# A change to a kernel

A Trainium2 kernel in raw Bass. Each change is traced through the code before it is run; then its result is given, and at the end why.

## The inputs

From the reference program:

~~~python
kernel_name = 'mk_adj_preln_d2_adj_r2_7ee320'
~~~

The reference program's inputs, by name, type and shape:

~~~text
x: float32 [8192, 128]
adj: float32 [8192, 8192]
L0_gnn_W: float32 [128, 128]
L0_gnn_b: float32 [128]
L1_gnn_gcn_w: float32 [128, 128]
L1_gnn_gcn_b: float32 [128]
L1_gnn_ln_g: float32 [128]
L1_gnn_ln_b: float32 [128]
L1_gnn_w_in: float32 [128, 512]
L1_gnn_conv_w: float32 [256, 4]
L1_gnn_conv_b: float32 [256]
L1_gnn_w_xp: float32 [256, 40]
L1_gnn_w_dt: float32 [8, 256]
L1_gnn_b_dt: float32 [256]
L1_gnn_A_log: float32 [256, 16]
L1_gnn_D_skip: float32 [256]
L1_gnn_w_out: float32 [256, 128]
~~~

## The kernel

This version passes the check below. Parts that the changes do not touch are left out, as marked.

~~~python
from contextlib import ExitStack
import concourse.bass as bass
from concourse import mybir
P = 128
N = 8192
F = 128
DI = 256
DS = 16
RANK = 8
HALVES = DI // P
# ... lines 11 to 25 stand in the diff
KP = 3 * NBC
KD = KP + RANK
CONV = 4
# ... lines 29 to 35 stand in the diff
def pass_a_order(i):
    lower, upper = list(range(BPS * i)), list(range(BPS * (i + 1), NB))
    total, products = len(lower) + len(upper), len(lower)
    return [(lower if (n + 1) * products // total > n * products // total else upper).pop(0) for n in range(total)]
# ... lines 40 to 45 stand in the diff
    loads += [("C", i, s) for i in range(NS) for s in range(BPS * (i + 1))]
    load_at = {key: q for q, key in enumerate(loads)}
    adds_at, blocks_at = {}, {}
    adds = blocks = 0
    for i in range(NS):
        for n, s in enumerate(pass_a_order(i)):
            adds += n > 0
            adds_at[load_at["A", i, s]] = adds + (n == 0)
            if s < BPS * i:
                blocks += 1
                blocks_at[load_at["A", i, s]] = blocks
# ... lines 57 to 76 stand in the diff
        if n == 5 and 0 <= k - 1 < NCH:
# ... lines 78 to 82 left out
    misc_at = {key: m for m, key in enumerate(misc)}
    with ExitStack() as ctx:
        def sb(name, shape, dt=F32):
            return ctx.enter_context(nc.sbuf_tensor(name, shape, dt))
        def sem(name):
            return ctx.enter_context(nc.semaphore(name))
        ring = sb("ring", [P, RING, BLOCK])
# ... lines 90 to 103 stand in the diff
        top[0] = after_xs
        s0 = work(STRIP)
        pre = work(STRIP)
        x1 = [work(STRIP) for _ in range(2)]
        l1_stage = work(STRIP)
        top[0] = 0
        def work2(*dims):
            size = 1
            for d in dims:
                size *= d
            v = work(size)
# ... lines 115 to 122 stand in the diff
        cv = work2(HALVES, T)
        u = [work2(HALVES, T) for _ in range(2)]
        sz = [work2(HALVES, T) for _ in range(2)]
        bcv = work2(T)
        dt = [work2(HALVES, T) for _ in range(2)]
        w = [work2(HALVES, T) for _ in range(2)]
# ... lines 129 to 135 stand in the diff
        ident = sb("ident", [P, P])
        pick = sb("pick", [KP, NBC], BF16)
        ones = sb("ones", [P, 1])
        w0t_sb = sb("w0t_sb", [P, F])
        b0_sb = sb("b0_sb", [P, F])
        gw_sb = sb("gw_sb", [P, F])
        gb_sb = sb("gb_sb", [P, F])
        ln_sb = sb("ln_sb", [P, 2])
        w_in_sb = sb("w_in_sb", [P, 2 * DI])
        conv_sb = sb("conv_sb", [P, HALVES, CONV])
        cols_sb = sb("cols_sb", [P, 3, HALVES])
# ... lines 147 to 151 left out
        dcol = sb("dcol", [P, N // P])
# ... lines 153 to 158 left out
        ps = ctx.enter_context(nc.psum_tensor("ps", [P, 8, MM], F32))
        acc0 = [ps[:, 0:2, :], ps[:, 2:4, :]]
        ps_deg = ps[:, 4, 0:TPS]
        acc1 = ps[:, 4:6, :]
        ps_w = ps[:, 6:8, :]
# ... lines 164 to 171 stand in the diff
        xs_in = [sem(f"xs_in{i}") for i in range(2)]
# ... lines 173 to 176 left out
        blocks_done = sem("blocks_done")
        diag_done = sem("diag_done")
# ... lines 179 to 182 left out
        normed = sem("normed")
        h0_ready = sem("h0_ready")
        part_ready = sem("part_ready")
        layer0_sum = sem("layer0_sum")
        s0_ready = sem("s0_ready")
        w_done = sem("w_done")
        x1_ready = sem("x1_ready")
# ... lines 190 to 199 stand in the diff
        sz_ready = sem("sz_ready")
        parts_ready = sem("parts_ready")
        ex_ready = sem("ex_ready")
        w1_ready = sem("w1_ready")
# ... lines 204 to 211 stand in the diff
        state_saved = sem("state_saved")
        mult_done = sem("mult_done")
# ... lines 214 to 222 left out
        def tile_of(h, t):
            return h[:, t * F:(t + 1) * F]
        def rows(v, n):
# ... lines 226 to 233 stand in the diff
            (ln_sb[:, 0:1], ln_g), (ln_sb[:, 1:2], ln_b), (w_in_sb[:, :], w_in),
# ... lines 235 to 240 left out
        def _(sp):
            def load(q):
                _, i, s = loads[q]
                old = q - RING
                if old >= 0:
                    if old in adds_at:
# ... lines 247 to 252 stand in the diff
                for s in pass_a_order(i):
                    load(load_at["A", i, s])
                for b in range(BPS):
                    if i:
                        sp.wait_ge(adds_done, adds_per_strip * i)
# ... lines 258 to 266 stand in the diff
            nc.gpsimd.memset(minus_half[:, :], -0.5).then_inc(consts_done, 1)
# ... lines 268 to 278 left out
            for g in range(FIRST_SLOT, LAST_SLOT):
# ... lines 280 to 282 left out
                if 0 <= k < NCH:
                    buf = hs[g % HSB]
# ... lines 285 to 292 stand in the diff
                        even = hs[(g - 1) % HSB]
                        nc.gpsimd.tensor_tensor(even, even, buf, ALU.add).then_inc(pair_done, 1)
        @block.vector
        def _(dve):
            steps = [0]
            def step(ins):
                steps[0] += 1
                ins.then_inc(dve_step, 1)
                dve.wait_ge(dve_step, steps[0])
            powers = [0]
            def norm_stats(tiles):
                n = len(tiles)
                for t, v in enumerate(tiles):
                    ins = nc.vector.bn_stats(stats[:, t, :], v)
                step(ins)
                for t in range(n):
                    ins = nc.vector.bn_aggr(mv[:, t, :], stats[:, t, :])
                step(ins)
                powers[0] += 1
                nc.vector.tensor_scalar(base[:, 0:n], mv[:, 0:n, 1], LN_EPS, None, ALU.add).then_inc(base_ready, 1)
            def norm_bias(n):
                dve.wait_ge(pow_done, powers[0])
                nc.vector.scalar_tensor_tensor(nmr[:, 0:n], mv[:, 0:n, 0], -1.0, rstd[:, 0:n],
                                               ALU.mult, ALU.mult).then_inc(norm_ready, 1)
# ... lines 317 to 325 left out
            for i in range(NS):
                order = [("ring", load_at["A", i, s]) for s in pass_a_order(i)] + [("diag", b) for b in range(BPS)]
                def arrived(where):
                    kind, q = where
                    if kind == "ring":
                        dve.wait_ge(ring_in[q % RING], 16 * (q // RING + 1))
                        return ring[:, q % RING, :]
                    dve.wait_ge(diag_in[q], 16 * (i + 1))
                    return diag[:, q, :]
# ... lines 335 to 355 left out
                nc.vector.tensor_copy(deg, rstd[:, :]).then_inc(norm_ready, 1)
                dve.wait_ge(norm_ready, powers[0])
# ... lines 358 to 389 stand in the diff
                    dve.wait_ge(b_ready, g + 1)
# ... lines 391 to 396 left out
                    if k:
                        dve.wait_ge(state_saved, g - DS + 1)
                    if g // 2 >= HSB // 2:
                        dve.wait_ge(nsum_done, g // 2 - HSB // 2 + 1)
# ... lines 401 to 415 stand in the diff
                        dve.wait_ge(misc_full, misc_at["out", qk - 1] + 1)
                    for h in range(HALVES):
                        ins = nc.vector.scalar_tensor_tensor(yg[:, h, :], u[qk % 2][:, h, :], cols_sb[:, 2, h:h + 1],
                                                             y_ps[:, h, :], ALU.mult, ALU.add)
                    ins.then_inc(y_free, 1)
                    dve.wait_ge(y_free, qk + 1)
                    nc.vector.tensor_tensor(yg, yg, sz[qk % 2], ALU.mult).then_inc(yg_ready, 1)
                if n == 4 and pk < NCH:
# ... lines 424 to 432 stand in the diff
                if n == 5 and pk < NCH:
                    norm_bias(CT)
# ... lines 435 to 442 stand in the diff
                    if pk:
# ... lines 444 to 451 left out
                    for tap in range(1, CONV):
                        ins = nc.vector.scalar_tensor_tensor(acc, xc[:, 1 + tap:1 + tap + T],
# ... lines 454 to 457 left out
                if n == 12 and pk < NCH:
# ... lines 459 to 464 stand in the diff
                    step(ins)
                    third = slice(2 * NBC, 3 * NBC)
                    step(nc.vector.tensor_tensor(bcv[third, :], bcv[third, :], pb[third, :], ALU.subtract))
                    nc.vector.tensor_copy(pb[third, :], bcv[third, :]).then_inc(parts_ready, 1)
# ... lines 469 to 482 left out
        def _(pe):
            def arrived(q):
                pe.wait_ge(ring_in[q % RING], 16 * (q // RING + 1))
                return ring[:, q % RING, :]
            def product(acc, h, s, blk, start, stop, todo=None):
                for a in range(JT):
                    for c in range(STRIP // MM):
                        last = nc.tensor.matmul(acc[:, c, :], tile_of(h, JT * s + a),
                                                blk[:, a * STRIP + c * MM:a * STRIP + (c + 1) * MM],
# ... lines 492 to 507 stand in the diff
                for t in range(TPS):
                    for a in range(JT):
                        last = nc.tensor.matmul(ps_deg[:, t:t + 1],
# ... lines 511 to 526 stand in the diff
                    src = s0
                for t in range(TPS):
                    last = nc.tensor.matmul(ps_w[:, t // CT, t % CT * F:(t % CT + 1) * F],
                                            src[:, t * P:(t + 1) * P], w0t_sb[:, :], start=True, stop=True)
# ... lines 531 to 566 stand in the diff
                    q = load_at["C", i, s]
                    blk = arrived(q) if (a, c) == (0, 0) else ring[:, q % RING, :]
                    if (s, a, c) == (0, 0, 0):
                        pe.wait_ge(normed, NORM_C)
# ... lines 571 to 575 left out
                    if (a, c) == (JT - 1, STRIP // MM - 1):
# ... lines 577 to 584 stand in the diff
                pk, qk = k + 1, k - 1
                if 0 <= g + 1 < NCH * DS:
# ... lines 587 to 589 left out
                        pe.wait_ge(dbu_done, g)
# ... lines 591 to 600 stand in the diff
                    first = G % (DS // 2) == 0
                    if first and G:
                        pe.wait_ge(y_free, G // (DS // 2))
# ... lines 604 to 608 left out
                    last.then_inc(nsum_done, 1)
# ... lines 610 to 624 stand in the diff
                                                    wo_sb[:, h, :], start=h == 0, stop=h == HALVES - 1)
                    last.then_inc(misc_full, 1)
# ... lines 627 to 645 stand in the diff
                        last.then_inc(misc_full, 1)
# ... lines 647 to 653 stand in the diff
        @block.scalar
        def _(act):
            for dst, src in weight_loads:
                act.dma_start(dst, src).then_inc(weights_in, 16)
            def load_xs(n, i):
                act.dma_start(xs[n % 2], x[:, i * STRIP:(i + 1) * STRIP]).then_inc(xs_in[n % 2], 16)
            def normalise(src, dst, n, func):
                for t in range(n):
                    last = nc.scalar.activation(dst[t], src[t], func, bias=nmr[:, t:t + 1], scale=rstd[:, t:t + 1])
                last.then_inc(normed, 1)
            load_xs(0, 0)
            load_xs(1, 1)
            act.wait_ge(weights_in, 16 * n_weights)
# ... lines 667 to 673 stand in the diff
                          [tile_of(h0, i * TPS + t) for t in range(TPS)], TPS, ACT.Relu)
                act.wait_ge(normed, i + 1)
                m = i + 2
                load_xs(m, m if m < NS else 2 * NS - 1 - m)
# ... lines 678 to 691 stand in the diff
                normalise([tile_of(x1[n % 2], t) for t in range(TPS)],
                          [tile_of(h1, i * TPS + t) for t in range(TPS)], TPS, ACT.Relu)
# ... lines 694 to 701 stand in the diff
                act.wait_ge(x1_out[b], 16 * NS // 2)
            act.wait_ge(l1_out, 16 * (NS - 1))
            act.wait_ge(w_done, NS)
            act.wait_ge(normed, NORM_C)
            for g in range(FIRST_SLOT, LAST_SLOT):
                k, n = divmod(g, DS)
# ... lines 708 to 717 stand in the diff
                        act.wait_ge(scan_done, 2 * g)
                    for h in range(HALVES):
# ... lines 720 to 764 stand in the diff
                        act.wait_ge(act_step, pk + 1)
                        nc.scalar.activation(ex, ex, ACT.Exp, scale=-1.0).then_inc(ex_ready, 1)
                    if n == 13:
# ... lines 768 to 774 stand in the diff
# ... lines 775 to 814 left out
~~~

## The check

Each version is built for the chip and then run in the instruction-level simulator with its race detector on. The run must end, and the outputs must be finite and agree with the reference within bounds. A version can fail by a data race, a semaphore race, a deadlock, NaN or inf, wrong values, a read of memory that it has not written, or a refusal by the build. The simulator fills memory that was never written with NaN and refuses most reads of bytes that still belong to an earlier tile.

## Change 1, to the kernel above

~~~diff
--- before.py
+++ after.py
@@ -11,15 +11,16 @@
 STRIP = 1024
 NS = N // STRIP
 TPS = STRIP // P
-BJ = 512
+BJ = 256
 JT = BJ // P
 NB = N // BJ
 BPS = STRIP // BJ
 BLOCK = JT * STRIP
 MM = 512
-RING = 4
+RING = 7
 T = 512
 NCH = N // T
+ARENA = 26 * STRIP
 CPS = STRIP // T
 CT = T // P
 NBC = 2 * DS
@@ -29,7 +30,9 @@
 LN_EPS = 1e-5
 DEG_EPS = 1e-9
 HSB = 4
+AHEAD = 4
 F32 = mybir.dt.float32
+F32R = mybir.dt.float32r
 BF16 = mybir.dt.bfloat16
 ALU = mybir.AluOpType
 ACT = mybir.ActivationFunctionType
@@ -40,6 +43,8 @@
 def build(nc, adj, x, w0t, b0, gcn_w, gcn_b, ln_g, ln_b, w_in, conv_w, conv_b, w_x, w_dt, b_dt, a_log, d_skip,
           w_out, ident_in, out):
     x1_dram = nc.dram_tensor("x1_scratch", (P, N // P * F), F32, kind="Internal").ap()
+    lower0_dram = nc.dram_tensor("lower0_scratch", (P, N), F32, kind="Internal").ap()
+    c_dram = nc.dram_tensor("c_scratch", (NCH, DS * T), F32, kind="Internal").ap()
     upper1_dram = nc.dram_tensor("upper1_scratch", (P, N), F32, kind="Internal").ap()
     loads = [("A", i, s) for i in range(NS) for s in pass_a_order(i)]
     loads += [("B", i, s) for i in reversed(range(NS)) for s in reversed(range(BPS * (i + 1), NB))]
@@ -57,20 +62,32 @@
         adds += BPS
     adds_per_strip = NB - 1
     assert adds == NS * adds_per_strip
+    pieces_at = {}
+    pieces = 0
     for q, (phase, _, _) in enumerate(loads):
-        if phase != "A":
+        if phase == "B":
+            pieces += JT
+            pieces_at[q] = pieces
+        if phase == "C":
             blocks += 1
             blocks_at[q] = blocks
     FIRST_SLOT, LAST_SLOT = -DS, NCH * DS + 8
-    products = {g: [] for g in range(FIRST_SLOT - 1, LAST_SLOT)}
-    for i in range(NS):
-        mms = [(i, s, a, h) for s in range(BPS * (i + 1)) for a in range(JT) for h in range(STRIP // MM)]
-        if i == 0:
-            products[FIRST_SLOT - 1] += mms
-            continue
-        start, end = DS * (CPS * i - 3) + 4, DS * (CPS * i - 1) + 2
-        for n, mm in enumerate(mms):
-            products[start + n * (end - start) // len(mms)].append(mm)
+    slots = list(range(FIRST_SLOT - 1, LAST_SLOT))
+    products = {g: [] for g in slots}
+    mms = [[(i, s, a, c) for s in range(BPS * (i + 1)) for a in range(JT) for c in range(STRIP // MM)]
+           for i in range(NS)]
+    products[FIRST_SLOT - 1] = mms[0]
+    handover = {0: FIRST_SLOT + 2}
+    start, end = FIRST_SLOT + 2, DS * (CPS * (NS - 1) - 1) + 2
+    total, n = sum(len(m) for m in mms[1:]), 0
+    for i in range(1, NS):
+        for mm in mms[i]:
+            products[max(start + n * (end - start) // total, handover[i - 1])].append(mm)
+            n += 1
+        handover[i] = min(start + n * (end - start) // total + 1, end)
+        assert handover[i] <= DS * (CPS * i - 1) + 2
+        assert i < 2 or handover[i] > DS * (CPS * (i - 1) - 2) + 4
+    block_end = {load_at["C", i, s]: g for g in slots for i, s, _, _ in products[g]}
     misc = []
     for g in range(FIRST_SLOT, LAST_SLOT):
         k, n = divmod(g, DS)
@@ -90,14 +107,18 @@
         diag_h1 = sb("diag_h1", [P, BPS * BLOCK])
         diag = diag_h1[:, :].rearrange("p (b c) -> p b c", b=BPS)
         h1 = diag_h1[:, 0:N]
-        arena = sb("arena", [P, 3 * N])
+        arena_offset = nc.sbuf_base
+        arena = sb("arena", [P, ARENA])
         h0 = arena[:, 0:N]
-        part = arena[:, N:2 * N]
-        top = [2 * N]
+        adj_parts = nc.alloc_sbuf_tensor_at("adj_parts", [P, 2, 2, STRIP], F32R, offset=arena_offset + 4 * N)
+        h_parts = nc.alloc_sbuf_tensor_at("h_parts", [P, 2, 2, 2, JT * F], F32R,
+                                          offset=arena_offset + 4 * (N + 4 * STRIP))
+        top = [N + 4 * STRIP + 8 * JT * F]
         def work(cols):
             top[0] += cols
-            assert top[0] <= 3 * N
+            assert top[0] <= ARENA
             return arena[:, top[0] - cols:top[0]]
+        l0_sums = [work(STRIP) for _ in range(2)]
         xs = [work(STRIP) for _ in range(2)]
         after_xs = top[0]
         rowacc = work(BLOCK)
@@ -115,8 +136,7 @@
             if len(dims) == 2:
                 v = v.rearrange("p (a b) -> p a b", a=dims[0])
             return v
-        s1 = work2(STRIP)
-        l1_part = s1
+        s1 = [work2(STRIP) for _ in range(2)]
         gbuf = work2(CT, F)
         h_t = work2(T)
         xcp = [work2(HALVES, T + CONV) for _ in range(2)]
@@ -129,7 +149,7 @@
         da = [work2(HALVES, T) for _ in range(2)]
         dbu = work2(HALVES, T)
         hs = [work2(HALVES, T) for _ in range(HSB)]
-        csb = [work2(T) for _ in range(2)]
+        csb = [work2(2, T) for _ in range(2)]
         yg = work2(HALVES, T)
         x1t = [work2(CT, F) for _ in range(2)]
         parts = [sb(f"parts{i}", [KP, T], BF16) for i in range(2)]
@@ -164,8 +184,7 @@
         acc_c = ps[:, 2:4, :]
         y_ps = ps[:, 0:2, :]
         b_ps = [ps[:, 4, :], ps[:, 5, :]]
-        c_ps = ps[:, 6, :]
-        m_ps = ps[:, 7, :]
+        misc_ps = [ps[:, 6, :], ps[:, 7, :]]
         weights_in = sem("weights_in")
         ring_in = [sem(f"ring_in{i}") for i in range(RING)]
         diag_in = [sem(f"diag_in{i}") for i in range(BPS)]
@@ -190,10 +209,17 @@
         x1_out = [sem(f"x1_out{i}") for i in range(2)]
         l1_staged = sem("l1_staged")
         l1_out = sem("l1_out")
-        l1_back = sem("l1_back")
+        l1_back = [sem(f"l1_back{i}") for i in range(2)]
+        l0_out = [sem(f"l0_out{i}") for i in range(2)]
+        l0_back = [sem(f"l0_back{i}") for i in range(2)]
+        hi_ready = sem("hi_ready")
+        lo_ready = sem("lo_ready")
+        h_hi_ready = sem("h_hi_ready")
+        h_lo_ready = sem("h_lo_ready")
+        pieces_done = sem("pieces_done")
         s1_ready = sem("s1_ready")
         misc_full = sem("misc_full")
-        misc_free = sem("misc_free")
+        misc_free = [sem(f"misc_free{i}") for i in range(2)]
         act_step = sem("act_step")
         conv_done = sem("conv_done")
         u_ready = sem("u_ready")
@@ -204,8 +230,8 @@
         log_ready = sem("log_ready")
         dt_ready = sem("dt_ready")
         b_ready = sem("b_ready")
-        c_ready = sem("c_ready")
-        c_copied = sem("c_copied")
+        c_out = sem("c_out")
+        c_in = [sem(f"c_in{i}") for i in range(2)]
         da_ready = sem("da_ready")
         dbu_done = sem("dbu_done")
         scan_done = sem("scan_done")
@@ -226,8 +252,11 @@
             return v.rearrange("p (t f) -> p t f", t=n)
         def halves(v):
             return v.rearrange("p (h c) -> p h c", c=MM)
+        def misc_of(kind, k):
+            return misc_ps[misc_at[kind, k] % 2]
         def evacuated(eng, kind, k):
-            eng.wait_ge(misc_free, misc_at[kind, k] + 1)
+            m = misc_at[kind, k]
+            eng.wait_ge(misc_free[m % 2], m // 2 + 1)
         weight_loads = [
             (ident[:, :], ident_in), (w0t_sb[:, :], w0t), (b0_sb[:, :], b0.to_broadcast([P, F])),
             (gw_sb[:, :], gcn_w), (gb_sb[:, :], gcn_b.to_broadcast([P, F])),
@@ -247,6 +276,8 @@
                         sp.wait_ge(adds_done, adds_at[old])
                     if old in blocks_at:
                         sp.wait_ge(blocks_done, blocks_at[old])
+                    if old in pieces_at:
+                        sp.wait_ge(lo_ready, pieces_at[old])
                     sp.wait_ge(ring_in[q % RING], 16 * (q // RING))
                 sp.dma_start(ring[:, q % RING, :], adj[s, i]).then_inc(ring_in[q % RING], 16)
             for i in range(NS):
@@ -258,9 +289,24 @@
                         sp.wait_ge(diag_done, i)
                         sp.wait_ge(diag_in[b], 16 * i)
                     sp.dma_start(diag[:, b, :], adj[BPS * i + b, i]).then_inc(diag_in[b], 16)
-            for q, (phase, _, _) in enumerate(loads):
-                if phase != "A":
+            first_c = load_at["C", 0, 0]
+            for q in range(load_at["B", NS - 2, NB - 1], first_c):
+                load(q)
+            q = first_c
+            for g in slots:
+                pair = (g + 2) // 2
+                if g % 2 == 0 and 0 <= pair < NCH * DS // 2:
+                    k, n = divmod(2 * pair, DS)
+                    sp.wait_ge(c_out, 16 * (k + 1))
+                    if pair >= 2:
+                        sp.wait_ge(mult_done, 2 * pair - 2)
+                        sp.wait_ge(c_in[pair % 2], 16 * (pair // 2))
+                    sp.dma_start(csb[pair % 2], c_dram[k:k + 1, n * T:(n + 2) * T].rearrange("a (n t) -> a n t", n=2)
+                                 .to_broadcast([P, 2, T])).then_inc(c_in[pair % 2], 16)
+                while q < len(loads) and block_end.get(q - RING, g) <= g:
                     load(q)
+                    q += 1
+            assert q == len(loads)
         @block.gpsimd
         def _(pool):
             nc.gpsimd.memset(ones[:, :], 1.0).then_inc(consts_done, 1)
@@ -285,8 +331,8 @@
                     pool.wait_ge(scan_done, 2 * (g + 1))
                     nc.gpsimd.tensor_copy(state[:, :, n:n + 1], buf[:, :, T - 1:T]).then_inc(state_saved, 1)
                     pool.wait_ge(state_saved, g + 1)
-                    pool.wait_ge(c_copied, g + 1)
-                    nc.gpsimd.tensor_tensor(buf, buf, csb[g % 2].unsqueeze(1).to_broadcast([P, HALVES, T]),
+                    pool.wait_ge(c_in[g // 2 % 2], 16 * (g // 4 + 1))
+                    nc.gpsimd.tensor_tensor(buf, buf, csb[g // 2 % 2][:, g % 2:g % 2 + 1, :].to_broadcast([P, HALVES, T]),
                                             ALU.mult).then_inc(mult_done, 1)
                     if n % 2:
                         pool.wait_ge(mult_done, g + 1)
@@ -358,32 +404,74 @@
                 hv = rows(h0[:, i * STRIP:(i + 1) * STRIP], TPS)
                 nc.vector.tensor_tensor(hv, hv, deg.unsqueeze(2).to_broadcast([P, TPS, F]),
                                         ALU.mult).then_inc(h0_ready, 1)
-            for n, i in enumerate(reversed(range(NS))):
-                mine = part[:, i * STRIP:(i + 1) * STRIP]
-                if n == 0:
-                    dve.wait_ge(part_ready, NS)
-                else:
+            def low_part(r, q, a):
+                buf, blk = r % 2, r // JT
+                if a == 0:
+                    s = loads[q][2]
+                    dve.wait_ge(h_hi_ready, 2 * (blk + 1))
+                    for layer, h in enumerate((h0, h1)):
+                        nc.vector.tensor_tensor(h_parts[:, blk % 2, layer, 1, :],
+                                                h[:, JT * s * F:JT * (s + 1) * F],
+                                                h_parts[:, blk % 2, layer, 0, :].bitcast(F32), ALU.subtract)\
+                            .then_inc(h_lo_ready, 1)
+                dve.wait_ge(hi_ready, r + 1)
+                nc.vector.tensor_tensor(adj_parts[:, buf, 1, :], ring[:, q % RING, a * STRIP:(a + 1) * STRIP],
+                                        adj_parts[:, buf, 0, :].bitcast(F32), ALU.subtract).then_inc(lo_ready, 1)
+            def complete(n, stage):
+                i = NS - 1 - n
+                if stage == 0 and n:
                     dve.wait_ge(layer0_sum, n)
+                    dve.wait_ge(l0_back[n % 2], 16 * (n // 2 + 1))
                     dve.wait_ge(w_done, n)
-                    nc.vector.tensor_tensor(halves(s0), acc0[i % 2], halves(mine), ALU.add).then_inc(s0_ready, 1)
-                dve.wait_ge(w_done, n + 1)
-                deg = dcol[:, i * TPS:(i + 1) * TPS].unsqueeze(2).to_broadcast([P, TPS, F])
-                pv = rows(pre, TPS)
-                step(nc.vector.tensor_tensor(pv, ps_w.rearrange("p b (t f) -> p (b t) f", f=F), deg, ALU.mult))
-                step(nc.vector.tensor_tensor(pv, pv, b0_sb[:, :].unsqueeze(1).to_broadcast([P, TPS, F]), ALU.add))
-                dve.wait_ge(xs_in[n % 2], 16 * (NS // 2 + n // 2 + 1))
-                if n >= 2:
-                    dve.wait_ge(x1_out[n % 2], 16 * (n // 2))
-                if n:
-                    dve.wait_ge(normed, NS + n)
-                nc.vector.scalar_tensor_tensor(x1[n % 2], pre, 0.0, xs[n % 2], ALU.max, ALU.add)\
-                    .then_inc(x1_ready, 1)
-                dve.wait_ge(x1_ready, n + 1)
-                norm_stats([tile_of(x1[n % 2], t) for t in range(TPS)])
-                norm_bias(TPS)
+                    nc.vector.tensor_tensor(halves(s0), acc0[i % 2], halves(l0_sums[n % 2]), ALU.add)\
+                        .then_inc(s0_ready, 1)
+                if stage == 1:
+                    dve.wait_ge(w_done, n + 1)
+                    deg = dcol[:, i * TPS:(i + 1) * TPS].unsqueeze(2).to_broadcast([P, TPS, F])
+                    pv = rows(pre, TPS)
+                    step(nc.vector.tensor_tensor(pv, ps_w.rearrange("p b (t f) -> p (b t) f", f=F), deg, ALU.mult))
+                    step(nc.vector.tensor_tensor(pv, pv, b0_sb[:, :].unsqueeze(1).to_broadcast([P, TPS, F]),
+                                                 ALU.add))
+                    dve.wait_ge(xs_in[n % 2], 16 * (NS // 2 + n // 2 + 1))
+                    if n >= 2:
+                        dve.wait_ge(x1_out[n % 2], 16 * (n // 2))
+                    if n:
+                        dve.wait_ge(normed, NS + n)
+                    nc.vector.scalar_tensor_tensor(x1[n % 2], pre, 0.0, xs[n % 2], ALU.max, ALU.add)\
+                        .then_inc(x1_ready, 1)
+                    dve.wait_ge(x1_ready, n + 1)
+                if stage == 3:
+                    norm_stats([tile_of(x1[n % 2], t) for t in range(TPS)])
+                if stage == 4:
+                    norm_bias(TPS)
+            for stage in range(5):
+                complete(0, stage)
+            r = 0
+            for n, i in enumerate(reversed(range(NS - 1))):
+                strip_pieces = [(load_at["B", i, s], a) for s in reversed(range(BPS * (i + 1), NB)) for a in range(JT)]
+                for m, (q, a) in enumerate(strip_pieces):
+                    if r >= 2:
+                        dve.wait_ge(pieces_done, r - 1)
+                    low_part(r, q, a)
+                    r += 1
+                    if n:
+                        complete(n, m)
+            for stage in range(5):
+                complete(NS - 1, stage)
             for g in range(FIRST_SLOT, LAST_SLOT):
                 k, n = divmod(g, DS)
                 pk, qk = k + 1, k - 1
+                for i in range(NS):
+                    if handover[i] != g:
+                        continue
+                    dve.wait_ge(blocks_done, blocks_at[load_at["C", i, BPS * (i + 1) - 1]])
+                    if i < NS - 1:
+                        dve.wait_ge(l1_back[i % 2], 16 * (i // 2 + 1))
+                        nc.vector.tensor_tensor(halves(s1[i % 2]), acc_c, halves(s1[i % 2]), ALU.add)\
+                            .then_inc(s1_ready, 1)
+                    else:
+                        dve.wait_ge(misc_full, misc_at["gcn", CPS * (i - 1) - 1] + 1)
+                        nc.vector.tensor_copy(halves(s1[i % 2]), acc_c).then_inc(s1_ready, 1)
                 if 0 <= k < NCH:
                     if n == 0:
                         dve.wait_ge(dt_ready, 2 * (k + 1))
@@ -401,15 +489,6 @@
                     for h in range(HALVES):
                         nc.vector.tensor_tensor_scan(hs[g % HSB][:, h, :], da[g % 2][:, h, :], dbu[:, h, :],
                                                      state[:, h, n:n + 1], ALU.mult, ALU.add).then_inc(scan_done, 1)
-                if n == 2 and pk < NCH and pk % CPS == 0:
-                    i = pk // CPS
-                    dve.wait_ge(blocks_done, blocks_at[load_at["C", i, BPS * (i + 1) - 1]])
-                    if i < NS - 1:
-                        dve.wait_ge(l1_back, 16 * (i + 1))
-                        nc.vector.tensor_tensor(halves(s1), acc_c, halves(l1_part), ALU.add).then_inc(s1_ready, 1)
-                    else:
-                        dve.wait_ge(misc_full, misc_at["gcn", pk - 1] + 1)
-                        nc.vector.tensor_copy(halves(s1), acc_c).then_inc(s1_ready, 1)
                 if n == 3 and 0 <= qk < NCH:
                     dve.wait_ge(nsum_done, DS // 2 * (qk + 1))
                     if qk:
@@ -424,9 +503,10 @@
                     dve.wait_ge(misc_full, misc_at["gcn", pk] + 1)
                     if pk:
                         dve.wait_ge(misc_full, misc_at["tr", pk - 1] + 1)
-                    nc.vector.tensor_tensor(gbuf, rows(m_ps, CT), gb_sb[:, :].unsqueeze(1).to_broadcast([P, CT, F]),
-                                            ALU.add).then_inc(misc_free, 1)
-                    dve.wait_ge(misc_free, misc_at["gcn", pk] + 1)
+                    nc.vector.tensor_tensor(gbuf, rows(misc_of("gcn", pk), CT),
+                                            gb_sb[:, :].unsqueeze(1).to_broadcast([P, CT, F]), ALU.add)\
+                        .then_inc(misc_free[misc_at["gcn", pk] % 2], 1)
+                    evacuated(dve, "gcn", pk)
                     step(nc.vector.tensor_scalar(gbuf, gbuf, 0.0, None, ALU.max))
                     dve.wait_ge(normed, NORM_C + pk)
                     norm_stats([gbuf[:, t, :] for t in range(CT)])
@@ -435,8 +515,8 @@
                 if n == 5 and 0 <= qk < NCH:
                     dve.wait_ge(misc_full, misc_at["out", qk] + 1)
                     dve.wait_ge(x1t_in[qk % 2], 16 * (qk // 2 + 1))
-                    nc.vector.tensor_tensor(x1t[qk % 2], rows(m_ps, CT), x1t[qk % 2], ALU.add)\
-                        .then_inc(misc_free, 1)
+                    nc.vector.tensor_tensor(x1t[qk % 2], rows(misc_of("out", qk), CT), x1t[qk % 2], ALU.add)\
+                        .then_inc(misc_free[misc_at["out", qk] % 2], 1)
                 if n in (8, 9) and pk < NCH:
                     h = n - 8
                     xc = xcp[pk % 2][:, h, :]
@@ -459,6 +539,7 @@
                     pb = parts[pk % 2]
                     evacuated(dve, "dbc", pk)
                     step(nc.vector.tensor_copy(pb[:, :], bcv[0:KP, :]))
+                    dve.wait_ge(c_out, 16 * (pk + 1))
                     step(nc.vector.tensor_tensor(bcv[0:KP, :], bcv[0:KP, :], pb[:, :], ALU.subtract))
                     for r in (1, 2):
                         ins = nc.vector.tensor_copy(pb[r * NBC:(r + 1) * NBC, :], bcv[r * NBC:(r + 1) * NBC, :])
@@ -492,16 +573,22 @@
                                                 start=start and a == 0, stop=stop and a == JT - 1)
                 return last
             pe.wait_ge(consts_done, 3)
+            def diagonal(i):
+                pe.wait_ge(h0_ready, i + 1)
+                for b in range(BPS):
+                    pe.wait_ge(diag_in[b], 16 * (i + 1))
+                    last = product(acc0[i % 2], h0, BPS * i + b, diag[:, b, :], i == 0 and b == 0, b == BPS - 1)
+                last.then_inc(diag_done, 1)
             for i in range(NS):
+                lower = [s for s in pass_a_order(i) if s < BPS * i]
                 if i >= 2:
                     pe.wait_ge(part_ready, i - 1)
-                first = True
-                for s in pass_a_order(i):
-                    if s < BPS * i:
-                        pe.wait_ge(h0_ready, s // BPS + 1)
-                        product(acc0[i % 2], h0, s, arrived(load_at["A", i, s]), first, False)\
-                            .then_inc(blocks_done, 1)
-                        first = False
+                for n, s in enumerate(lower):
+                    if n == min(AHEAD, len(lower) - BPS):
+                        diagonal(i - 1)
+                    pe.wait_ge(h0_ready, s // BPS + 1)
+                    product(acc0[i % 2], h0, s, arrived(load_at["A", i, s]), n == 0, False)\
+                        .then_inc(blocks_done, 1)
                 pe.wait_ge(adds_done, adds_per_strip * (i + 1))
                 if i:
                     pe.wait_ge(h0_ready, i)
@@ -511,16 +598,11 @@
                                                 rowacc[:, a * STRIP + t * P:a * STRIP + (t + 1) * P], ones[:, :],
                                                 start=a == 0, stop=a == JT - 1)
                 last.then_inc(fold_done, 1)
-                pe.wait_ge(h0_ready, i + 1)
-                for b in range(BPS):
-                    pe.wait_ge(diag_in[b], 16 * (i + 1))
-                    last = product(acc0[i % 2], h0, BPS * i + b, diag[:, b, :], first, b == BPS - 1)
-                    first = False
-                last.then_inc(diag_done, 1)
+            diagonal(NS - 1)
             def through_w(n, i):
                 if n == 0:
-                    pe.wait_ge(part_ready, NS)
-                    src = part[:, i * STRIP:(i + 1) * STRIP]
+                    pe.wait_ge(l0_back[0], 16)
+                    src = l0_sums[0]
                 else:
                     pe.wait_ge(s0_ready, n)
                     pe.wait_ge(x1_ready, n)
@@ -531,36 +613,37 @@
                 last.then_inc(w_done, 1)
             pe.wait_ge(weights_in, 16 * n_weights)
             through_w(0, NS - 1)
+            def split_product(acc, r, a, layer, start, stop):
+                buf, blk = r % 2, r // JT
+                for adj_part, h_part in ((0, 0), (0, 1), (1, 0)):
+                    if adj_part:
+                        pe.wait_ge(lo_ready, r + 1)
+                    for c in range(STRIP // MM):
+                        last = nc.tensor.matmul(
+                            acc[:, c, :], h_parts[:, blk % 2, layer, h_part, a * F:(a + 1) * F],
+                            adj_parts[:, buf, adj_part, c * MM:(c + 1) * MM],
+                            start=start and (adj_part, h_part) == (0, 0), stop=stop and adj_part == 1)
+                return last
+            r = 0
             for n, i in enumerate(reversed(range(NS - 1))):
-                blocks = list(reversed(range(BPS * (i + 1), NB)))
-                jobs = []
-                for m, s in enumerate(blocks):
-                    jobs.append((0, s))
+                strip_pieces = [(s, a) for s in reversed(range(BPS * (i + 1), NB)) for a in range(JT)]
+                if n < 2:
+                    pe.wait_ge(part_ready, NS)
+                else:
+                    pe.wait_ge(s0_ready, n - 1)
+                for m, (s, a) in enumerate(strip_pieces):
+                    start, stop = m == 0, m == len(strip_pieces) - 1
+                    pe.wait_ge(hi_ready, r + 1)
+                    pe.wait_ge(h_lo_ready, 2 * (r // JT + 1))
+                    last = split_product(acc0[i % 2], r, a, 0, start, stop)
+                    if stop:
+                        last.then_inc(layer0_sum, 1)
+                    if start and n:
+                        pe.wait_ge(l1_staged, n)
+                    split_product(acc1, r, a, 1, start, stop).then_inc(pieces_done, 1)
+                    r += 1
                     if m == 0 and n:
-                        jobs.append(("w", None))
-                    if m < len(blocks) - BPS:
-                        jobs.append((1, s))
-                jobs += [(1, s) for s in blocks[-BPS:]]
-                for layer, s in jobs:
-                    if layer == "w":
                         through_w(n, i + 1)
-                        continue
-                    q = load_at["B", i, s]
-                    blk = arrived(q)
-                    if layer == 0:
-                        if s == blocks[0]:
-                            if n < 2:
-                                pe.wait_ge(part_ready, NS)
-                            else:
-                                pe.wait_ge(s0_ready, n - 1)
-                        last = product(acc0[i % 2], h0, s, blk, s == blocks[0], s == blocks[-1])
-                        if s == blocks[-1]:
-                            last.then_inc(layer0_sum, 1)
-                    else:
-                        pe.wait_ge(normed, NS + NS - s // BPS)
-                        if s == blocks[0] and n:
-                            pe.wait_ge(l1_staged, n)
-                        product(acc1, h1, s, blk, s == blocks[0], s == blocks[-1]).then_inc(blocks_done, 1)
             through_w(NS - 1, 0)
             def c_products(mms):
                 for i, s, a, c in mms:
@@ -577,8 +660,9 @@
                         last.then_inc(blocks_done, 1)
             def use_misc(key):
                 m = misc_at[key]
-                if m:
-                    pe.wait_ge(misc_free, m)
+                if m >= 2:
+                    pe.wait_ge(misc_free[m % 2], m // 2)
+                return misc_ps[m % 2]
             c_products(products[FIRST_SLOT - 1])
             for g in range(FIRST_SLOT, LAST_SLOT):
                 k, n = divmod(g, DS)
@@ -591,10 +675,6 @@
                     pv = parts[kk % 2]
                     nc.tensor.matmul(b_ps[(g + 1) % 2], pick[:, nn:nn + 1].to_broadcast([KP, P]), pv[:, :],
                                      start=True, stop=True).then_inc(b_ready, 1)
-                    if g + 1:
-                        pe.wait_ge(c_copied, g + 1)
-                    nc.tensor.matmul(c_ps, pick[:, DS + nn:DS + nn + 1].to_broadcast([KP, P]), pv[:, :],
-                                     start=True, stop=True).then_inc(c_ready, 1)
                 G, odd = divmod(g - 4, 2)
                 if not odd and 0 <= G < NCH * DS // 2:
                     pe.wait_ge(pair_done, G + 1)
@@ -610,15 +690,15 @@
                 if pk < NCH:
                     if n == 3:
                         pe.wait_ge(s1_ready, pk // CPS + 1)
-                        use_misc(("gcn", pk))
+                        m_ps = use_misc(("gcn", pk))
                         for t in range(CT):
                             c = pk % CPS * T + t * P
-                            last = nc.tensor.matmul(m_ps[:, t * F:(t + 1) * F], s1[:, c:c + P], gw_sb[:, :],
+                            last = nc.tensor.matmul(m_ps[:, t * F:(t + 1) * F], s1[pk // CPS % 2][:, c:c + P], gw_sb[:, :],
                                                     start=True, stop=True)
                         last.then_inc(misc_full, 1)
                 if n == 5 and 0 <= qk < NCH:
                     pe.wait_ge(yg_ready, qk + 1)
-                    use_misc(("out", qk))
+                    m_ps = use_misc(("out", qk))
                     for t in range(CT):
                         for h in range(HALVES):
                             last = nc.tensor.matmul(m_ps[:, t * F:(t + 1) * F], yg[:, h, t * P:(t + 1) * P],
@@ -627,19 +707,19 @@
                 if pk < NCH:
                     if n == 6:
                         pe.wait_ge(normed, NORM_C + pk + 1)
-                        use_misc(("tr", pk))
+                        m_ps = use_misc(("tr", pk))
                         for t in range(CT):
                             last = nc.tensor.transpose(m_ps[:, t * P:(t + 1) * P], gbuf[:, t, :], ident[:, :])
                         last.then_inc(misc_full, 1)
                     if 7 <= n <= 10:
                         c = n - 7
                         evacuated(pe, "tr", pk)
-                        use_misc((f"xz{c}", pk))
+                        m_ps = use_misc((f"xz{c}", pk))
                         nc.tensor.matmul(m_ps, w_in_sb[:, c * P:(c + 1) * P], h_t, start=True, stop=True)\
                             .then_inc(misc_full, 1)
                     if n == 11:
                         pe.wait_ge(u_ready, pk + 1)
-                        use_misc(("dbc", pk))
+                        m_ps = use_misc(("dbc", pk))
                         for h in range(HALVES):
                             last = nc.tensor.matmul(m_ps[0:KD, :], wx_sb[:, h, :], u[pk % 2][:, h, :],
                                                     start=h == 0, stop=h == HALVES - 1)
@@ -647,7 +727,7 @@
                     if n == 12:
                         for h in range(HALVES):
                             evacuated(pe, "dbc", pk)
-                            use_misc((f"dt{h}", pk))
+                            m_ps = use_misc((f"dt{h}", pk))
                             nc.tensor.matmul(m_ps, wdt_sb[KP:KD, h * P:(h + 1) * P], bcv[KP:KD, :],
                                              start=True, stop=True).then_inc(misc_full, 1)
                 c_products(products[g])
@@ -667,7 +747,11 @@
             nc.scalar.activation(a_sb[:, :, :], a_sb[:, :, :], ACT.Exp).then_inc(a_done, 1)
             def move_part(i):
                 act.wait_ge(diag_done, i + 1)
-                nc.scalar.activation(halves(part[:, i * STRIP:(i + 1) * STRIP]), acc0[i % 2], ACT.Copy).then_inc(part_ready, 1)
+                if i >= 2:
+                    act.wait_ge(l0_out[i % 2], 16 * (i // 2))
+                nc.scalar.activation(halves(l0_sums[i % 2]), acc0[i % 2], ACT.Copy).then_inc(part_ready, 1)
+                act.wait_ge(part_ready, i + 1)
+                act.dma_start(lower0_dram[:, i * STRIP:(i + 1) * STRIP], l0_sums[i % 2]).then_inc(l0_out[i % 2], 16)
             for i in range(NS):
                 act.wait_ge(norm_ready, 2 * i + 1)
                 normalise([tile_of(xs[i % 2], t) for t in range(TPS)],
@@ -678,14 +762,29 @@
                 if i:
                     move_part(i - 1)
             move_part(NS - 1)
-            for n, i in enumerate(reversed(range(NS))):
-                if n:
-                    act.wait_ge(blocks_done, blocks_at[load_at["B", i, BPS * (i + 1)]])
-                    if n > 1:
-                        act.wait_ge(l1_out, 16 * (n - 1))
-                    nc.scalar.activation(halves(l1_stage), acc1, ACT.Copy).then_inc(l1_staged, 1)
-                    act.wait_ge(l1_staged, n)
-                    act.dma_start(upper1_dram[:, i * STRIP:(i + 1) * STRIP], l1_stage).then_inc(l1_out, 16)
+            def load_l0(n):
+                i = NS - 1 - n
+                act.dma_start(l0_sums[n % 2], lower0_dram[:, i * STRIP:(i + 1) * STRIP]).then_inc(l0_back[n % 2], 16)
+            for b in range(2):
+                act.wait_ge(l0_out[b], 16 * NS // 2)
+            for n in range(2):
+                load_l0(n)
+            def high_part(r, q, a):
+                buf, blk = r % 2, r // JT
+                if r >= 2:
+                    act.wait_ge(pieces_done, r - 1)
+                if a == 0:
+                    s = loads[q][2]
+                    for layer, h in enumerate((h0, h1)):
+                        if layer:
+                            act.wait_ge(normed, NS + NS - s // BPS)
+                        nc.scalar.activation(h_parts[:, blk % 2, layer, 0, :], h[:, JT * s * F:JT * (s + 1) * F],
+                                             ACT.Copy).then_inc(h_hi_ready, 1)
+                    act.wait_ge(ring_in[q % RING], 16 * (q // RING + 1))
+                nc.scalar.activation(adj_parts[:, buf, 0, :], ring[:, q % RING, a * STRIP:(a + 1) * STRIP],
+                                     ACT.Copy).then_inc(hi_ready, 1)
+            def layer1_input(n):
+                i = NS - 1 - n
                 act.wait_ge(norm_ready, 2 * NS + n + 1)
                 if n == 0:
                     act.wait_ge(diag_done, NS)
@@ -694,8 +793,32 @@
                 act.dma_start(x1_dram[:, i * STRIP:(i + 1) * STRIP], x1[n % 2]).then_inc(x1_out[n % 2], 16)
                 m = n + 2
                 if m < NS:
-                    act.wait_ge(x1_ready, n + 1)
                     load_xs(m, NS - 1 - m)
+                    if n:
+                        act.wait_ge(s0_ready, n)
+                    else:
+                        act.wait_ge(w_done, 1)
+                    load_l0(m)
+            def move_layer1(n, i):
+                act.wait_ge(pieces_done, pieces_at[load_at["B", i, BPS * (i + 1)]])
+                if n:
+                    act.wait_ge(l1_out, 16 * n)
+                nc.scalar.activation(halves(l1_stage), acc1, ACT.Copy).then_inc(l1_staged, 1)
+                act.wait_ge(l1_staged, n + 1)
+                act.dma_start(upper1_dram[:, i * STRIP:(i + 1) * STRIP], l1_stage).then_inc(l1_out, 16)
+            layer1_input(0)
+            r = 0
+            for n, i in enumerate(reversed(range(NS - 1))):
+                strip_pieces = [(load_at["B", i, s], a) for s in reversed(range(BPS * (i + 1), NB)) for a in range(JT)]
+                for m, (q, a) in enumerate(strip_pieces):
+                    high_part(r, q, a)
+                    r += 1
+                    if n and m == 0:
+                        move_layer1(n - 1, i + 1)
+                    if n and m == 5:
+                        layer1_input(n)
+            move_layer1(NS - 2, 0)
+            layer1_input(NS - 1)
             def load_x1t(k):
                 act.dma_start(x1t[k % 2], rows(x1_dram[:, k * T:(k + 1) * T], CT)).then_inc(x1t_in[k % 2], 16)
             for b in range(2):
@@ -708,10 +831,6 @@
                 pk, qk = k + 1, k - 1
                 if 0 <= g + 1 < NCH * DS:
                     kk, nn = divmod(g + 1, DS)
-                    act.wait_ge(c_ready, g + 2)
-                    if g + 1 >= 2:
-                        act.wait_ge(mult_done, g)
-                    nc.scalar.activation(csb[(g + 1) % 2], c_ps, ACT.Copy).then_inc(c_copied, 1)
                     if nn == 0:
                         act.wait_ge(dt_ready, 2 * kk + 1)
                     if g + 1 >= 2:
@@ -720,45 +839,50 @@
                         last = nc.scalar.activation(da[(g + 1) % 2][:, h, :], dt[kk % 2][:, h, :], ACT.Exp,
                                                     scale=a_sb[:, h, nn:nn + 1])
                     last.then_inc(da_ready, 1)
-                if n == 0 and pk < NCH and pk % CPS == 0 and pk // CPS < NS - 1:
-                    i = pk // CPS
-                    if pk:
-                        act.wait_ge(misc_full, misc_at["gcn", pk - 1] + 1)
-                    act.dma_start(l1_part, upper1_dram[:, i * STRIP:(i + 1) * STRIP]).then_inc(l1_back, 16)
+                for i in range(NS - 1):
+                    if max(handover[i] - 2, FIRST_SLOT) == g:
+                        if i >= 2:
+                            act.wait_ge(misc_full, misc_at["gcn", CPS * (i - 1) - 1] + 1)
+                        act.dma_start(s1[i % 2], upper1_dram[:, i * STRIP:(i + 1) * STRIP])\
+                            .then_inc(l1_back[i % 2], 16)
                 if n == 1 and 0 <= k < NCH:
                     if k >= 2:
                         act.wait_ge(out_done[k % 2], 16 * (k // 2))
                     load_x1t(k)
                 ex, w1 = w[pk % 2], dt[pk % 2]
                 if pk < NCH:
-                    def evacuate(key, dst, src, **more):
+                    def evacuate(key, dst, **more):
                         act.wait_ge(misc_full, misc_at[key] + 1)
+                        src = misc_of(*key)[0:dst.shape[0], :]
                         nc.scalar.activation(dst, src, ACT.Identity if more else ACT.Copy, **more)\
-                            .then_inc(misc_free, 1)
+                            .then_inc(misc_free[misc_at[key] % 2], 1)
                     if n == 5:
                         act.wait_ge(norm_ready, 3 * NS + pk + 1)
                         g4 = [gbuf[:, t, :] for t in range(CT)]
                         normalise(g4, g4, CT, ACT.Identity)
                     if n == 6:
-                        evacuate(("tr", pk), h_t, m_ps, scale=ln_sb[:, 0:1], bias=ln_sb[:, 1:2])
+                        evacuate(("tr", pk), h_t, scale=ln_sb[:, 0:1], bias=ln_sb[:, 1:2])
                     if n in (7, 8):
                         if pk >= 2:
                             act.wait_ge(conv_done, HALVES * pk)
-                        evacuate((f"xz{n - 7}", pk), xcp[pk % 2][:, n - 7, CONV:CONV + T], m_ps)
+                        evacuate((f"xz{n - 7}", pk), xcp[pk % 2][:, n - 7, CONV:CONV + T])
                     if n in (9, 10):
                         if pk >= 2:
                             act.wait_ge(yg_ready, pk - 1)
-                        evacuate((f"xz{n - 7}", pk), sz[pk % 2][:, n - 9, :], m_ps)
+                        evacuate((f"xz{n - 7}", pk), sz[pk % 2][:, n - 9, :])
                     if n == 10:
                         act.wait_ge(conv_done, HALVES * (pk + 1))
                         nc.scalar.activation(u[pk % 2], cv, ACT.Silu).then_inc(u_ready, 1)
                         evacuated(act, "xz3", pk)
                         nc.scalar.activation(sz[pk % 2], sz[pk % 2], ACT.Silu).then_inc(sz_ready, 1)
                     if n == 11:
-                        evacuate(("dbc", pk), bcv[0:KD, :], m_ps[0:KD, :])
+                        evacuate(("dbc", pk), bcv[0:KD, :])
+                        evacuated(act, "dbc", pk)
+                        act.dma_start(c_dram[pk:pk + 1, :].rearrange("a (n t) -> (a n) t", n=DS), bcv[DS:2 * DS, :])\
+                            .then_inc(c_out, 16)
                     if n == 12:
                         for h in range(HALVES):
-                            evacuate((f"dt{h}", pk), cv[:, h, :], m_ps, bias=cols_sb[:, 1, h:h + 1],
+                            evacuate((f"dt{h}", pk), cv[:, h, :], bias=cols_sb[:, 1, h:h + 1],
                                      scale=1.0)
                         evacuated(act, "dt1", pk)
                         nc.scalar.activation(ex, cv, ACT.Abs).then_inc(act_step, 1)
@@ -768,7 +892,7 @@
                         act.wait_ge(w1_ready, pk + 1)
                         nc.scalar.activation(w1, w1, ACT.Ln).then_inc(log_ready, 1)
                 if n == 6 and 0 <= qk < NCH:
-                    act.wait_ge(misc_free, misc_at["out", qk] + 1)
+                    evacuated(act, "out", qk)
                     act.dma_start(rows(out[:, qk * T:(qk + 1) * T], CT), x1t[qk % 2]).then_inc(out_done[qk % 2], 16)
             for b in range(2):
                 act.wait_ge(out_done[b], 16 * NCH // 2)
~~~

### Trace

1. The hunks, in order.
 - Constants: BJ 512→256 (JT 2, NB 32, BPS 4, BLOCK 2048), RING 7, ARENA 26*1024, AHEAD, F32R.
 - New DRAM scratch `lower0_dram`, `c_dram`.
 - `pieces_at` for B loads. C products spread by `handover`, with `block_end`.
 - Arena: `adj_parts` and `h_parts` alias it as F32R; `l0_sums` replaces `part`; two `s1`; `csb` holds pairs.
 - PSUM: `c_ps` gone, banks 6 and 7 become `misc_ps`.
 - Semaphores: `l0_*`, `hi_ready`, `lo_ready`, `h_*`, `pieces_done`, paired `misc_free`, `c_out`, `c_in`.
 - SP: B loads, then C loads mixed with `csb` broadcasts.
 - Pool: reads `csb` by pair.
 - DVE: `low_part`, staged `complete`, handover by slot, a `c_out` wait.
 - PE: `diagonal` delayed, `split_product`, misc ping-pong, C matmul removed.
 - ACT: `move_part` to DRAM, `high_part`, `move_layer1`, `layer1_input`, C store.

2. Space. Before: ring 64 KiB, diag_h1 32, arena 96, total 192. After: 7*8=56, 4*8=32, 104, total 192. There is no growth. Phase A/B arena in floats: 8192+4096+2048+2048+2048=18432, then s0, pre, x1, l1_stage reach 23552. Phase C from s1 to x1t sums to 26128. Both are below 26624. `adj_parts` takes 8192..12288 and `h_parts` 12288..14336, matching `top`.

3. Operands. `matmul` gets F32R on both sides, 128 stationary columns, 512 moving, one bank per `c`. The producers write F32R on ScalarE and VectorE, and the high half is read back with `.bitcast(F32)`. hi*hi, hi*lo and lo*hi are summed, so only lo*lo is dropped. Both engines may read and write SBUF. Whether `nc.sbuf_base` is exactly the arena's address rests on the allocator; the Trainium skill does not say.

4. Pass A. Does delaying `diagonal(i-1)` lock the PE? At i=1, `min(4, 0)`=0, so it precedes all products. At i=2 it follows four blocks, s=0..3, needing only `h0_ready` 1. At i=7 it again follows four. Blocks of strip i-1 are the last four of `lower`, so they come after it. `part_ready >= i-1` needs `move_part(i-2)`, fed by `diagonal(i-2)` issued in strip i-1. SP's diagonal load waits `diag_done` i, reached in PE strip i without needing those new diagonal blocks. No cycle appears.

5. `l0_sums[i % 2]` at i=2 waits `l0_out` 16, at i=6 48: the previous store is finished. After the loop both counts reach 64 before `load_l0`. `load_l0(2)` waits `w_done` 1, the reader of l0_sums[0]; later ones wait `s0_ready` n, whose instruction read `l0_sums[n % 2]`. Closed. The removed `x1_ready` wait before `load_xs` is covered by `norm_ready`, since DVE itself waited `x1_ready` before the statistics.

6. Phase B pieces. Strip n has 8+8n pieces. Piece r uses buffer r%2, and all writers wait `pieces_done >= r-1`, so piece r-2 is finished; the increment is on the layer-1 matmul, after layer 0 in the PE's order, and the Trainium skill states that matmuls complete in program order. For r=2, `pieces_done` 1 means piece 0 is done. `h_parts[blk % 2]` at r=4 needs pieces 0 and 1, and `pieces_done` 3 covers them. DVE's reads of the high halves are covered because PE waited `lo_ready` and `h_lo_ready` first.

7. Can SP overwrite a ring slot still read? `lo_ready >= pieces_at[old]` comes after DVE's read, which waited `hi_ready`, after ACT's read. DVE has no own `ring_in` wait, but `hi_ready` follows ACT's `ring_in` wait. C loads over B slots take the same wait. Closed.

8. Does phase B lock? Strip n=1, m=0: ACT makes the high part, then `move_layer1(0, 6)` waits 8 pieces. PE does layer 0, waits `l1_staged` 1, does layer 1, then `through_w` waits `s0_ready` 1. DVE does `low_part` before `complete(1, 0)`, which waits `layer0_sum` 1 and l0_back[1], both available. At m=1 `w_done` 2 follows. `norm_bias` is at DVE m=4 and `layer1_input(1)` at ACT m=5. h1 of strip 6 is first read at m=8. The last strip, n=6, reads its newest strip from m=48. Accumulators: n=2 waits `s0_ready` 1 before reusing acc0[0]. No cycle or bank conflict.

9. Handover slots. 560 products from i=1 on spread over -14..210. The values are -14, -1, 19, 44, 76, 115, 159, 210; upper bounds 18, 50, 82, 114, 146, 178, 210 and lower bounds 4, 36, 68, 100, 132, 164 all hold. Strip i=1's last product is in slot -2, before DVE's slot -1. The next strip starts no earlier than -1. The PE wait protecting `acc_c` there falls in lines 571 to 575, left out; nothing printed removes it.

10. `s1[i % 2]` reload at slot handover-2 for i=2 is slot 17, waiting `misc_full` of gcn 1, issued in slot 3. For i=6 it is slot 157 and gcn 9, slot 131. For i=7 DVE waits gcn 11, slot 163. `l1_back` counts are 16*(i//2+1). The first load lies over h0, but ACT waited `w_done` NS, after all PE pieces and thus DVE's reads.

11. Misc banks. Use m waits `m//2` on its parity, exactly the evacuation of m-2; readers wait `m//2+1`. gcn and out are freed by DVE, the others by ACT. Can two increments of one parity be unordered? Use m cannot be written, hence not evacuated, before m-2 was freed. Closed. Banks 6 and 7 were `ps_w`; `s1_ready` puts gcn after DVE's last read.

12. C path. ACT waits its own evacuation, then stores `bcv[DS:2 * DS, :]`; DVE waits `c_out` 16*(pk+1) before changing `bcv`. SP at g=-2 waits `c_out` 16 and loads pair 0; at g=2, pair 2 waits `mult_done` 2 and c_in[0] 16. Pool at g=4 waits c_in[0] 32, the same pair; at g=255, pair 127, c_in[1] 1024. `csb` overlies `l1_stage`, whose last DMA ACT awaited before the slots. The DMA page's warning against sharing a semaphore among DMAs in flight is met: two `c_in`, each awaited before reuse.

13. Can SP's mixed order lock? At even slot g it needs `mult_done` g, so PE through the start of slot g-2 and products up to g-3. A block loaded at slot L is first used at L or later, since `block_end` of the block seven earlier is L. While SP waits for PE to end slot L, pairs through at least slot L+2 are already requested, and PE slot L needs Pool's `csb` multiplies only to L-3. At g=14 `c_out` 32 comes from ACT slot 11. No cycle.

14. Removed ACT waits `c_ready` and `mult_done`. `da` keeps `scan_done` 2*g. The next `bcv` write at n=11 follows `conv_done` of that chunk, issued by DVE after the previous parts work. Closed.

15. No printed line yields a fault. The riskiest new access is the two-buffer `adj_parts` and ring handoff across three engines, closed by `pieces_done >= r-1` and `lo_ready >= pieces_at[old]`. The residue is the aliased address and omitted lines. A pass is forecast.

Verdict before the run: it passes the check (chance of passing: 83 in 100).

### Result

The version passed the check.

## Why change 1 passed

A near version failed with a semaphore race:

~~~text
SemaphoreRace: Activation (I-18259) waits for semaphore $148 misc_free >= 20, which can be met by DVE (I-6501) (incremented it to 20) and also by Activation (I-18257) (incremented it to 21): on hardware the wait may pass after either.
~~~

From that version to this one (the hunks that bear on the fault; 3 others are left out):

~~~diff
--- before.py
+++ after.py
@@ -220,5 +220,5 @@
         s1_ready = sem("s1_ready")
         misc_full = sem("misc_full")
-        misc_free = sem("misc_free")
+        misc_free = [sem(f"misc_free{i}") for i in range(2)]
         act_step = sem("act_step")
         conv_done = sem("conv_done")
@@ -256,5 +256,6 @@
             return misc_ps[misc_at[kind, k] % 2]
         def evacuated(eng, kind, k):
-            eng.wait_ge(misc_free, misc_at[kind, k] + 1)
+            m = misc_at[kind, k]
+            eng.wait_ge(misc_free[m % 2], m // 2 + 1)
         weight_loads = [
             (ident[:, :], ident_in), (w0t_sb[:, :], w0t), (b0_sb[:, :], b0.to_broadcast([P, F])),
@@ -503,7 +504,8 @@
                     if pk:
                         dve.wait_ge(misc_full, misc_at["tr", pk - 1] + 1)
-                    nc.vector.tensor_tensor(gbuf, rows(misc_of("gcn", pk), CT), gb_sb[:, :].unsqueeze(1).to_broadcast([P, CT, F]),
-                                            ALU.add).then_inc(misc_free, 1)
-                    dve.wait_ge(misc_free, misc_at["gcn", pk] + 1)
+                    nc.vector.tensor_tensor(gbuf, rows(misc_of("gcn", pk), CT),
+                                            gb_sb[:, :].unsqueeze(1).to_broadcast([P, CT, F]), ALU.add)\
+                        .then_inc(misc_free[misc_at["gcn", pk] % 2], 1)
+                    evacuated(dve, "gcn", pk)
                     step(nc.vector.tensor_scalar(gbuf, gbuf, 0.0, None, ALU.max))
                     dve.wait_ge(normed, NORM_C + pk)
@@ -515,5 +517,5 @@
                     dve.wait_ge(x1t_in[qk % 2], 16 * (qk // 2 + 1))
                     nc.vector.tensor_tensor(x1t[qk % 2], rows(misc_of("out", qk), CT), x1t[qk % 2], ALU.add)\
-                        .then_inc(misc_free, 1)
+                        .then_inc(misc_free[misc_at["out", qk] % 2], 1)
                 if n in (8, 9) and pk < NCH:
                     h = n - 8
@@ -660,5 +662,5 @@
                 m = misc_at[key]
                 if m >= 2:
-                    pe.wait_ge(misc_free, m - 1)
+                    pe.wait_ge(misc_free[m % 2], m // 2)
                 return misc_ps[m % 2]
             c_products(products[FIRST_SLOT - 1])
@@ -854,5 +856,5 @@
                         src = misc_of(*key)[0:dst.shape[0], :]
                         nc.scalar.activation(dst, src, ACT.Identity if more else ACT.Copy, **more)\
-                            .then_inc(misc_free, 1)
+                            .then_inc(misc_free[misc_at[key] % 2], 1)
                     if n == 5:
                         act.wait_ge(norm_ready, 3 * NS + pk + 1)
@@ -891,5 +893,5 @@
                         nc.scalar.activation(w1, w1, ACT.Ln).then_inc(log_ready, 1)
                 if n == 6 and 0 <= qk < NCH:
-                    act.wait_ge(misc_free, misc_at["out", qk] + 1)
+                    evacuated(act, "out", qk)
                     act.dma_start(rows(out[:, qk * T:(qk + 1) * T], CT), x1t[qk % 2]).then_inc(out_done[qk % 2], 16)
             for b in range(2):
~~~

The near version broke at the misc ping-pong. Two uses may now be in flight, in banks 6 and 7. DVE frees `gcn` and `out`, and ACT frees the rest.

The near version counted both on one `misc_free`. Its `act.wait_ge(misc_free, misc_at["out", qk] + 1)` likely names the failing wait. Counting the PE's uses gives 9 for each of the first two chunks, then `gcn` 18, `out` 19, `tr` 20, so the wait is for 20. DVE's `out` evacuation was to bring 20 and ACT's `tr` evacuation 21, matching the message. `use_misc` only waited for `m - 1`, so the two evacuations were unordered and either could supply the twentieth count.

The rule behind the message: an increment that a wait did not count, and that could meet the wait in place of one it counted, must be ordered after the wait or after the increments that it counted. On a chip the store of `x1t` could then start before DVE's add (not run).

Here `out` 19 counts on `misc_free[1]` and `tr` 20 on `misc_free[0]`. Within one parity, `pe.wait_ge(misc_free[m % 2], m // 2)` holds use m until m-2 is evacuated, so increments follow one another whichever engine makes them. The kernel before the change was safe with one counter because its `use_misc` waited for all m evacuations.

The trace in hindsight. The forecast was right. Step 11 decided it: it asked whether two increments of one parity can be unordered, and closed it with the wait on the evacuation of m-2, the very fault of the near version. One detail of step 13 is false: at slot 160 SP also needs the products of slot 158, not only those up to 157, because DVE hands strip 6 over in slot 159 before its scan, and that strip's last product is in slot 158. The blocks for those products were requested by slot 158, so the step's conclusion stands. The recounts agree: 192 KiB before and after, 26128 floats, 560 products, handovers -14 to 210, and c_in[1] at 1024. Step 15 ranked the `adj_parts` handoff as riskiest; its waits hold too. Step 9 rested on left-out lines for `acc_c`, and step 3 on the allocator for the aliased address; the pass settles both for the simulator only.

To carry over. When one buffer becomes a ping-pong pair freed by two engines, check that a shared free-counter still has its increments ordered; a counter per buffer, with each use waiting for the previous evacuation of that buffer, restores it.
